# A change to a kernel

A Trainium2 kernel in raw Bass. Each change is traced through the code before it is run; then its result is given, and at the end why.

## The inputs

From the reference program:

~~~python
kernel_name = 'mk_prb_d2_jaxref_r8_fa9b73'
~~~

The reference program's inputs, by name, type and shape:

~~~text
L0_attn_x: float32 [4, 1024, 128]
L0_attn_Wqkv: float32 [128, 384]
L0_attn_bqkv: float32 [384]
L0_attn_Wout: float32 [128, 128]
L0_attn_bout: float32 [128]
L0_ffn_wqkv: float32 [24, 128]
L0_ffn_w1: float32 [8, 704, 128]
L0_ffn_w2: float32 [8, 128, 352]
L1_attn_W_in: float32 [128, 512]
L1_attn_conv_k: float32 [4, 128, 256]
L1_attn_conv_b: float32 [256]
L1_attn_W_x: float32 [256, 96]
L1_attn_W_dt: float32 [64, 256]
L1_attn_b_dt: float32 [256]
L1_attn_A_log: float32 [256, 16]
L1_attn_D: float32 [256]
L1_attn_W_out: float32 [256, 128]
L1_ffn_w_gate: float32 [352, 128]
L1_ffn_w_up: float32 [352, 128]
L1_ffn_w_down: float32 [128, 352]
~~~

## The kernel

This version passes the check below. Parts that the changes do not touch are left out, as marked.

~~~python
from contextlib import ExitStack
import numpy as np
import concourse.bass as bass
from concourse import mybir
F32 = mybir.dt.float32
BF16 = mybir.dt.bfloat16
I32 = mybir.dt.int32
U32 = mybir.dt.uint32
ALU = mybir.AluOpType
ACT = mybir.ActivationFunctionType
AX = mybir.AxisListType
P = 128
B, N = 4, 1024
TILES = N // P
HALF = N // 2
HEADS, DH = 16, 8
BAND = 64
NPAD = N + 2 * BAND
SETS = 4
HPS = HEADS // SETS
EXPERTS, F = 8, 352
CH = [(0, 128), (128, 128), (256, 96)]
DI, NST, DTR, TAPS = 256, 16, 64, 4
BLK = 16
# ... lines 25 to 29 left out
def program(nc, x, Wqkv, bqkv, Wout, bout, wr, w1, w2, W_in, conv_k, conv_b, W_x, W_dt, b_dt, A_log, Dp, W_out,
# ... lines 31 to 33 left out
    with ExitStack() as ctx:
# ... lines 35 to 40 left out
        wqkv_s = sb("wqkv_s", [P, 3 * P])
        wout_s = sb("wout_s", [P, SETS, P])
        wrT = sb("wrT", [P, 3 * EXPERTS])
        win_s = sb("win_s", [P, 2 * DI])
        conv_s = sb("conv_s", [P, TAPS, DI])
        wdt_in = sb("wdt_in", [P, 2, DTR])
        wbc_in = sb("wbc_in", [P, 2, 3, 2 * NST])
        wdt_s = sb("wdt_s", [DTR, DI])
# ... lines 49 to 57 left out
        bqk = sb("bqk", [P, 2])
        bv_b = sb("bv_b", [P, P])
        bo_b = sb("bo_b", [P, P])
        cb_s = sb("cb_s", [P, 2])
        bdt_s = sb("bdt_s", [P, 2])
# ... lines 63 to 66 left out
        one_s = sb("one_s", [P, 1])
        x0 = sb("x0", [P, TILES, P])
        x1 = sb("x1", [P, TILES, P])
        xq = sb("xq", [P, TILES, P])
        xnT = sb("xnT", [P, NPAD])
        qs = [sb(f"qs{s}", [P, HPS, N], BF16) for s in range(2)]
        ks = [sb(f"ks{s}", [P, HPS, NPAD], BF16) for s in range(2)]
        vaug = sb("vaug", [P, TILES + 1, HEADS, DH + 1])
# ... lines 75 to 77 left out
        delta = sb("delta", [P, 2, N])
        du = sb("du", [P, 2, N])
        bcp = sb("bcp", [96, N], BF16)
# ... lines 81 to 108 left out
        with ExitStack() as sec:
            x_in = sb("x_in", [P, TILES, P], F32, sec)
            xn = [sb(f"xn{k}", [P, TILES, P], F32, sec) for k in range(2)]
            xnT1 = sb("xnT1", [P, N], F32, sec)
# ... lines 113 to 116 left out
            xs = [sb(f"xs{g}", [P, TAPS - 1 + N], F32, sec) for g in range(2)]
            dtr = sb("dtr", [DTR, N], F32, sec)
            bc = sb("bc", [96, N], F32, sec)
            bch = sb("bch", [96, N], BF16, sec)
            tqx = sb("tqx", [P, N], F32, sec)
            full = sb("full", [P, N], F32, sec)
# ... lines 123 to 125 left out
            pr = sb("pr", [P, TILES, EXPERTS, EXPERTS], F32, sec)
# ... lines 127 to 132 left out
            amx = sb("amx", [P, TILES * P // BLK], F32, sec)
            rix = sb("rix", [P, TILES * P // BLK], F32, sec)
# ... lines 135 to 147 left out
        def bank(i, n=1):
            return ps[:, i:i + n, :].rearrange("p a b -> p (a b)")
        S = {name: sem(name) for name in SIGNALS}
# ... lines 151 to 172 left out
        def quantise(dve, chain, src, v, t, am, ri, n, least):
            v3 = v.rearrange("p (n k) -> p n k", k=BLK)
            src3 = src.rearrange("p (n k) -> p n k", k=BLK)
            am3, ri3 = am.unsqueeze(2).broadcast_to([P, n, BLK]), ri.unsqueeze(2).broadcast_to([P, n, BLK])
            chain(dve.tensor_reduce(am, src3, AX.X, ALU.max, apply_absolute_value=True))
            chain(dve.tensor_scalar(am, am, 1.0 / 6.0, least, ALU.mult, ALU.max))
            chain(dve.reciprocal(ri, am))
            chain(dve.tensor_tensor(v3, src3, ri3, ALU.mult))
            chain(dve.tensor_scalar(t.bitcast(I32), v.bitcast(I32), 0x7F800000, None, ALU.bitwise_and))
            chain(dve.tensor_scalar(t, t, 1.0, 1.5 * 2.0 ** 22, ALU.max, ALU.mult))
            chain(dve.scalar_tensor_tensor(out=v, in0=v, scalar=1.0 - 2.0 ** -24, in1=t, op0=ALU.mult, op1=ALU.add))
            chain(dve.tensor_tensor(v, v, t, ALU.subtract))
            chain(dve.tensor_tensor(v3, v3, am3, ALU.mult))
        @block.sync
        def _(sp):
            ctx.enter_context(nc.allow_non_contiguous_dma(reason="biases and per-channel constants, a few KB"))
            n = 0
            for dst, src in (
                (wqkv_s[:, :], Wqkv), (win_s[:, :], W_in), (conv_s[:, :, :], conv_k.rearrange("t i o -> i t o")),
                (wdt_in[:, :, :], W_x[:, 0:DTR].rearrange("(h p) c -> p h c", p=P)),
                (wdt_s[:, :], W_dt), (wo2_s[:, :, :], W_out.rearrange("(h p) c -> p h c", p=P)),
                (bqk[:, :], bqkv[0:2 * P].rearrange("(a p) -> p a", p=P)),
                (bv_b[:, :], bqkv[2 * P:3 * P].unsqueeze(0).broadcast_to([P, P])),
                (bo_b[:, :], bout.unsqueeze(0).broadcast_to([P, P])),
                (cb_s[:, :], conv_b.rearrange("(a p) -> p a", p=P)), (bdt_s[:, :], b_dt.rearrange("(a p) -> p a", p=P)),
# ... lines 198 to 204 left out
            ) + tuple((wbc_in[:, :, r, :], W_x[:, DTR:].rearrange("(h p) c -> p h c", p=P)) for r in range(3)):
# ... lines 206 to 208 left out
            for h in range(HPS):
                sp.dma_start(wout_s[32 * h:32 * h + DH, :, :], Wout.rearrange("(s h c) n -> h c s n", h=HPS, c=DH)[h]).then_inc(S["w_in"], 16)
# ... lines 211 to 223 left out
            for s in range(2):
                k3 = ks[s]
                sp.dma_start(qs[s][R_VALID:R_VALID + 1, :, :], ones_row[0:1, 0:HPS * N].rearrange("o (h t) -> o h t", h=HPS)).then_inc(S["rowdma"], 16)
# ... lines 227 to 230 left out
            def stack(a, s):
                for j in range(3):
                    src = parts_d[a, j, s * HPS * DH:(s + 1) * HPS * DH, :].rearrange("(h c) t -> c h t", c=DH)
                    for r in range(3):
                        row = (j * 3 + r if a == 0 else r * 3 + j) * DH
                        dst = qs[s % 2][row:row + DH, :, :] if a == 0 else ks[s % 2][row:row + DH, :, BAND:BAND + N]
# ... lines 237 to 289 left out
        def _(pool):
# ... lines 291 to 303 left out
            c(pool.affine_select(out=mask_q[:, :], in_=mask_q[:, :], compare_op=ALU.is_ge, fill=NEG, base=2 * BAND,
# ... lines 305 to 312 left out
            c(pool.memset(one_s[:, :], 1.0))
# ... lines 314 to 319 left out
            c(pool.memset(xnT[:, :], 0.0))
            c(pool.memset(vaug[:, :, :, DH:DH + 1], 1.0))
# ... lines 322 to 328 left out
            pool.memset(r3[:, :, 0:BAND], NEG)
            pool.memset(r3[:, :, BAND + N:NPAD], NEG).then_inc(S["rowset"], 1)
            for name, k in CREDIT.items():
                pool.sem_inc(S[name], k)
            def C(b0, b1):
# ... lines 334 to 336 left out
                if b0 is not None:
                    for a in range(2):
                        pool.wait_ge(S["hi_r"], b0 * 2 + a + 1)
                        pool.tensor_tensor(rest[:, :], full[:, :], part[:, 0, :], ALU.subtract).then_inc(S["rest1_r"], 1)
                        pool.wait_ge(S["mid_r"], b0 * 2 + a + 1)
                        pool.tensor_tensor(part[:, 2, :], rest[:, :], part[:, 1, :], ALU.subtract).then_inc(S["lo_r"], 1)
                    pool.wait_ge(S["lo_r"], b0 * 2 + 2)
            def M(b0, b1):
                if b1 is None:
                    return
                with pool.Fori(0, 2) as tb:
                    w = b1 * 2 + tb
                    def product(n_, g):
# ... lines 350 to 353 left out
                        pool.tensor_tensor(dBu[g][n_ % 2][:, :], du[:, g, bass.ds(tb * HALF, HALF)], bs[n_ % 2][:, :], ALU.mult)\
                            .then_inc(S["dBu_r"], 1)
                    def pair(e, g):
# ... lines 357 to 359 left out
                        pool.tensor_tensor(hcs[g][:, :], hc[g][0][:, :], hc[g][1][:, :], ALU.add).then_inc(S["hcs_r"], 1)
# ... lines 361 to 376 left out
        def _(act):
            act.wait_ge(S["w_in"], 16 * N_W)
            act.activation(A_s[:, :, :], al_s[:, :, :], ACT.Exp).then_inc(S["a_neg"], 1)
            for e in range(EXPERTS):
                for k in range(3):
                    act.wait_ge(S["st_tr"], 9 * e + 3 * k + 3)
                    o = bank(3 * (e % 2) + k)
                    if k < 2:
                        act.copy(w1T[:, e, k * F:(k + 1) * F], o[:, 0:F]).then_inc(S["st_cp"], 1)
                    else:
                        act.copy(w2T[:, e, 0:2, :], o[:, 0:2 * P].rearrange("p (c h) -> p c h", c=2))
                        act.copy(w2T[0:96, e, 2, :], o[0:96, 2 * P:3 * P]).then_inc(S["st_cp"], 1)
            act.wait_ge(S["wg_t"], 7)
            act.copy(wguT[:, :], ps[:, 6:8, 0:F]).then_inc(S["wg_c"], 1)
# ... lines 391 to 393 left out
            act.copy(wrT[:, :], bank(1)[:, 0:24]).then_inc(S["wg_c"], 1)
            def C(b0, b1):
                if b1 is not None:
                    act.wait_ge(S["ln1"], b1 + 1)
                    act.activation(std[1][:, :], mv[1][:, :, 1], ACT.Sqrt, bias=eps_s[:, :]).then_inc(S["std1_r"], 1)
                if b0 is not None:
                    act.wait_ge(S["ln0"], b0 + 1)
                    act.activation(std[0][:, :], mv[0][:, :, 1], ACT.Sqrt, bias=eps_s[:, :]).then_inc(S["std0_r"], 1)
                if b1 is not None:
                    for h in range(2):
                        act.wait_ge(S["xnT1_p"], b1 * 2 + h + 1)
                        act.copy(xnT1[:, h * HALF:(h + 1) * HALF], bank(h)).then_inc(S["xnT1_r"], 1)
# ... lines 406 to 442 stand in the diff
                        if b0 is None:
                            return
                        v = (b0 * 2 + tb) * 24 + k
                        m = CH[k % 3][1]
                        act.wait_ge(S["a_p"], v + 1)
                        act.wait_ge(S["h_r"], nth("h_r", v - 2))
                        act.activation(sa[k % 2][0:m, :], bank(k % 2)[0:m, :], ACT.Tanh, scale=0.5).then_inc(S["sa_r"], 1)
                    def b_copy(n_):
                        if b1 is None:
                            return
# ... lines 453 to 455 left out
                        act.copy(bs[n_ % 2][:, :], bank(4)).then_inc(S["bb_r"], 1)
                    def decay(n_, g):
# ... lines 458 to 462 left out
                        act.activation(dA[g][n_ % 2][:, :], delta[:, g, bass.ds(tb * HALF, HALF)], ACT.Exp,
                                       scale=A_s[:, g, n_:n_ + 1]).then_inc(S["dA_r"], 1)
# ... lines 465 to 479 left out
            def T(b0, b1):
                def minus_max(s):
                    v = b0 * SETS + s
                    act.wait_ge(S["nmT_p"], nth("nmT_p", v))
                    act.wait_ge(S["mp_out"], v * 16 + 1)
                    act.copy(nmT[:, :], bank(5).bitcast(BF16)[0:3 * HPS, :]).then_inc(S["nmT_r"], 1)
                def probs(s, i, par):
                    w = (b0 * SETS + s) * TILES + i
                    act.wait_ge(S["s2_p"], w + 1)
                    act.wait_ge(S["pv_p"], nth("pv_p", w - 2))
                    act.activation(pt[par][:, :, :, :], bank(2 * par, 2), ACT.Exp, scale=float(DH) ** -0.5).then_inc(S["p_r"], 1)
                def first_pass(s):
                    if b1 is None:
                        return
                    for i in range(TILES):
                        j, f = i % 2, b1 * TILES + i
                        if s == 0:
                            act.wait_ge(S["xqT_p"], nth("xqT_p", f))
                            act.wait_ge(S["gu_p"], nth("gu_p", f - 2))
                            act.copy(xqT[j][:, :], bank(5)[:, j * P:(j + 1) * P]).then_inc(S["xqT_r"], 1)
                            act.wait_ge(S["gu_p"], nth("gu_p", f))
                            act.wait_ge(S["hb_r"], nth("hb_r", f - 2))
                            act.activation(tg[j][:, :], bank(6)[:, 0:F], ACT.Tanh, scale=0.5).then_inc(S["tg_r"], 1)
                        else:
                            act.wait_ge(S["hqT_p"], nth("hqT_p", f))
                            act.wait_ge(S["dn_p"], nth("dn_p", f - 2))
                            act.copy(hqT[j][:, 0:2, :], bank(5 - j)[:, 0:2 * P].rearrange("p (c t) -> p c t", c=2))
                            act.copy(hqT[j][0:96, 2, :], bank(5 - j)[0:96, 2 * P:3 * P]).then_inc(S["hqT_r"], 1)
                def gather(s, half):
                    act.wait_ge(S["pv_p"], nth("pv_p", (b0 * SETS + s) * TILES + 4 * half + 3))
                    act.copy(att[:, s, half * HALF:(half + 1) * HALF], bank(4 + half)).then_inc(S["o_c"], 1)
# ... lines 511 to 527 left out
        def _(pe):
# ... lines 529 to 538 left out
            pe.wait_ge(S["q_w"], 18)
            for k in range(2):
                for c, (f0, m) in enumerate(CH):
                    pe.transpose(bank(6 + k)[:, f0:f0 + m], stg_s[0:m, 3 * k + c, :], ident[0:m, 0:m]).then_inc(S["wg_t"], 1)
            pe.wait_ge(S["st_cp"], 3 * EXPERTS)
            pe.transpose(bank(1)[:, 0:24], wr_s[:, :], ident[0:24, 0:24]).then_inc(S["wg_t"], 1)
            for c, (f0, m) in enumerate(CH):
                pe.transpose(bank(0)[0:m, c * P:(c + 1) * P], std_s[:, f0:f0 + m], ident[:, :]).then_inc(S["wg_t"], 1)
            pe.wait_ge(S["wg_c"], 3)
            def turn(k, name):
                for h in range(2):
                    for i in range(4):
# ... lines 551 to 616 stand in the diff
                        if b0 is None:
                            return
                        v = (b0 * 2 + tb) * 24 + k
                        f0, m = CH[k % 3]
                        if gate:
                            pe.wait_ge(S["h_r"], nth("h_r", v - 1))
                        else:
                            pe.wait_ge(S["h1_r"], nth("h1_r", v - 2))
                        pe.matmul(bank(2 if gate else k % 2)[0:m, :], w1T[:, k // 3, gate * F + f0:gate * F + f0 + m],
                                  xnT[:, bass.ds(tb * HALF + BAND, HALF)], start=True, stop=True).then_inc(S["g_p" if gate else "a_p"], 1)
                    def down(e, s):
# ... lines 628 to 630 left out
                        if s == 0:
                            pe.wait_ge(S["h_r"], nth("h_r", 3 * v + 2))
                            pe.wait_ge(S["o_r"], nth("o_r", v - 1))
# ... lines 634 to 636 left out
                        if s == 3:
                            t.then_inc(S["o_p"], 1)
                    def spread(n_, which):
# ... lines 640 to 646 left out
                        pe.matmul(bank(4 + which), sel[:, which * NST + n_:which * NST + n_ + 1].broadcast_to([96, P]),
                                  bcp[:, bass.ds(tb * HALF, HALF)], start=True, stop=True).then_inc(S["cc_p" if which else "bb_p"], 1)
# ... lines 649 to 654 left out
                    if b1 is not None:
                        pe.wait_ge(S["yg_r"], nth("yg_r", (b1 * 2 + tb) * 2 - 1))
# ... lines 657 to 687 left out
            def T(b0, b1):
                def scores_q(s, i):
# ... lines 690 to 694 left out
                    pe.wait_ge(S["max_r"], nth("max_r", w - 2))
# ... lines 696 to 703 left out
                    t.then_inc(S["s1_p"], 1)
                def gate_turn(i):
                    f = b1 * TILES + i
                    pe.wait_ge(S["xqT_r"], nth("xqT_r", f - 2))
                    pe.transpose(bank(5)[:, (i % 2) * P:(i % 2 + 1) * P], xq[:, i, :], ident[:, :]).then_inc(S["xqT_p"], 1)
                def gate_up(i):
                    f = b1 * TILES + i
                    pe.wait_ge(S["xqT_r"], nth("xqT_r", f))
                    pe.wait_ge(S["hb_r"], nth("hb_r", f - 1))
                    for k in range(2):
                        t = pe.matmul(bank(6 + k)[:, 0:F], xqT[i % 2][:, :], wguT[:, k * F:(k + 1) * F], start=True, stop=True)
                    t.then_inc(S["gu_p"], 1)
                def down_turn(i):
                    f = b1 * TILES + i
                    pe.wait_ge(S["hqT_r"], nth("hqT_r", f - 2))
                    for c, (f0, m) in enumerate(CH):
                        t = pe.transpose(bank(5 - i % 2)[0:m, c * P:(c + 1) * P], hb[:, i, f0:f0 + m], ident[:, :])
                    t.then_inc(S["hqT_p"], 1)
                def down(i):
                    f = b1 * TILES + i
                    pe.wait_ge(S["hqT_r"], nth("hqT_r", f))
# ... lines 725 to 730 left out
                    t.then_inc(S["dn_p"], 1)
                def first_pass(s):
                    if s >= 2 and b0 is not None:
                        pe.wait_ge(S["stack_in"], b0 * 16 * 72 + 16 * 18 * (s + 1))
                        pe.wait_ge(S["p_r"], nth("p_r", (b0 * SETS + 1) * TILES + TILES - 1))
                        pe.wait_ge(S["o_c"], nth("o_c", (b0 * SETS + 1) * 2 + 1))
# ... lines 737 to 751 left out
                def turn_max(s):
# ... lines 753 to 755 left out
                    if b1 is not None and s in (0, 2):
                        name = "xqT_r" if s == 0 else "hqT_r"
                        pe.wait_ge(S[name], nth(name, b1 * TILES + TILES - 1))
                    pe.wait_ge(S["nmT_r"], nth("nmT_r", v - 1))
                    pe.wait_ge(S["nm_lo"], v + 1)
# ... lines 761 to 763 left out
                    t.then_inc(S["nmT_p"], 1)
                def second_pass(s):
# ... lines 766 to 768 left out
                    def scores_k(i):
                        pe.wait_ge(S["p_r"], nth("p_r", base + i - 2))
# ... lines 771 to 776 left out
                        t.then_inc(S["s2_p"], 1)
                    def values(i):
                        o = bank(4 + i // 4)
                        if i % 4 == 0:
                            pe.wait_ge(S["o_c"], nth("o_c", (b0 * SETS + s) * 2 + i // 4 - 2))
                            pe.matmul(o, identb[:, :], zerob[:, :], start=True, stop=True, skip_group_check=True)
                        pe.wait_ge(S["p_r"], nth("p_r", base + i))
                        for j in range(2):
                            for h in range(HPS):
                                t = pe.matmul(o[32 * h:32 * h + DH + 1, (i % 4) * P:(i % 4 + 1) * P], vaug[:, i + j, s * HPS + h, :],
# ... lines 787 to 789 left out
                    pe.wait_ge(S["max_r"], nth("max_r", (b0 * SETS + s // 2 * 2 + 1) * TILES + TILES - 1))
                    if b1 is not None and s == 2:
                        pe.wait_ge(S["hqT_r"], nth("hqT_r", b1 * TILES + TILES - 1))
# ... lines 793 to 805 left out
                if b0 is not None:
                    pe.wait_ge(S["att_r"], nth("att_r", (b0 + 1) * 2 * SETS - 1))
                    for h in range(2):
# ... lines 809 to 812 left out
                        t.then_inc(S["wo_p"], 1)
            sections(pe, M, T, C)
        @block.vector
        def _(dve):
            qn = 0
            def wchain(ins):
                nonlocal qn
                qn += 1
                ins.then_inc(S["q_w"], 1)
                dve.wait_ge(S["q_w"], qn)
            for c in (2, 5):
                dve.memset(stg_s[96:P, c, :], 0.0).then_inc(S["stz"], 1)
            dve.wait_ge(S["stz"], 2)
            dve.wait_ge(S["w_in"], 16 * N_W)
            gu = stg_s[:, :, :].rearrange("p c d -> p (c d)")
            quantise(dve, wchain, gu, gu, tw[:, :], am_w[:, :], ri_w[:, :], 48, 1e-12)
            quantise(dve, wchain, std_s[:, :], std_s[:, :], tw[:, 0:F], am_w[:, 0:F // BLK], ri_w[:, 0:F // BLK], F // BLK, 1e-12)
            assert qn == 18
            dve.wait_ge(S["a_neg"], 1)
            dve.tensor_scalar(A_s[:, :, :], A_s[:, :, :], -1.0, None, ALU.mult).then_inc(S["a_neg"], 1)
# ... lines 833 to 840 left out
            def C(b0, b1):
                link0, n0 = chain("link0", None if b0 is None else b0 * N_LINK0)
                link1, n1 = chain("link1", None if b1 is None else b1 * N_LINK1)
                def spread_of(k, src, name, at):
                    for i in range(TILES):
                        t = dve.bn_stats(stats[:, i, :], src[:, i, :])
                    (link1 if k else link0)(t)
# ... lines 848 to 852 left out
                def normalise(k, src, at):
                    dve.wait_ge(S[f"std{k}_r"], at + 1)
                    (link1 if k else link0)(dve.reciprocal(rstd[k][:, :], std[k][:, :]))
                    for i in range(TILES):
                        t = dve.tensor_scalar(xn[k][:, i, :], src[:, i, :], mv[k][:, i, 0:1], rstd[k][:, i:i + 1], ALU.subtract, ALU.mult)
                    t.then_inc(S[f"xn{k}_r"], 1)
                def split(a):
                    dve.wait_ge(S["full_r"], b0 * 2 + a + 1)
                    dve.tensor_copy(part[:, 0, :], full[:, :]).then_inc(S["hi_r"], 1)
                    dve.wait_ge(S["rest1_r"], b0 * 2 + a + 1)
                    dve.tensor_copy(part[:, 1, :], rest[:, :]).then_inc(S["mid_r"], 1)
# ... lines 864 to 867 left out
                    spread_of(0, x_in, "ln0", b0)
                if b1 is not None:
                    normalise(1, x0, b1)
                    for g in range(2):
                        t = dve.memset(xs[g][:, 0:TAPS - 1], 0.0)
                    t.then_inc(S["xs_pad"], 1)
                if b0 is not None:
                    normalise(0, x_in, b0)
                    if b1 is not None:
                        dve.wait_ge(S["x1_r"], b1 + 1)
# ... lines 878 to 912 stand in the diff
                    sh = [P, TILES, EXPERTS, EXPERTS]
                    rq = rt[:, :, 0:8].unsqueeze(3).broadcast_to(sh)
                    rk = rt[:, :, 8:16].unsqueeze(2).broadcast_to(sh)
                    rv = rt[:, :, 16:24].unsqueeze(2).broadcast_to(sh)
                    mx, num, dn = r64
# ... lines 918 to 924 stand in the diff
                    link0(dve.tensor_reduce(dn[:, :, :], pr[:, :, :, :], AX.X, ALU.add))
                    link0(dve.tensor_tensor(pr[:, :, :, :], pr[:, :, :, :], rv, ALU.mult))
                    link0(dve.tensor_reduce(num[:, :, :], pr[:, :, :, :], AX.X, ALU.add))
                    link0(dve.reciprocal(dn[:, :, :], dn[:, :, :]))
                    link0(dve.tensor_tensor(num[:, :, :], num[:, :, :], dn[:, :, :], ALU.mult))
                    settle(dve)
                    for i in range(TILES):
                        t = dve.max(top[:, i, :], num[:, i, :])
                    link0(t)
                    settle(dve)
                    for i in range(TILES):
                        t = dve.max_index(topi[:, i, :], top[:, i, :], num[:, i, :])
# ... lines 937 to 942 stand in the diff
                    link0(dve.tensor_tensor(pw[2][:, :], pw[0][:, :], pw[1][:, :], ALU.mult))
                    s3 = [P, TILES, EXPERTS]
                    io = iota8[:, :].unsqueeze(1).broadcast_to(s3)
                    link0(dve.tensor_tensor(score[:, :, :], io, topf[:, :, 0:1].broadcast_to(s3), ALU.is_equal))
                    link0(dve.tensor_tensor(eqs[:, :, :], io, topf[:, :, 1:2].broadcast_to(s3), ALU.is_equal))
# ... lines 948 to 960 stand in the diff
                if b1 is not None:
                    dve.memset(carry[:, :, :], 0.0).then_inc(S["carry_r"], 1)
                settle(dve)
                with dve.Fori(0, 2) as tb:
                    def hidden(k):
                        if b0 is None:
                            return
                        v = (b0 * 2 + tb) * 24 + k
                        m = CH[k % 3][1]
                        dve.wait_ge(S["sa_r"], v + 1)
                        dve.scalar_tensor_tensor(out=sa[k % 2][0:m, :], in0=sa[k % 2][0:m, :], scalar=1.0, in1=bank(k % 2)[0:m, :],
                                                 op0=ALU.add, op1=ALU.mult).then_inc(S["h1_r"], 1)
                    def times_g(k):
# ... lines 974 to 977 left out
                        dve.wait_ge(S["h1_r"], nth("h1_r", v))
                        dve.wait_ge(S["g_p"], v + 1)
                        if k % 3 == 0 and e >= 2:
                            dve.wait_ge(S["o_p"], (b0 * 2 + tb) * EXPERTS + e - 1)
                        dve.tensor_tensor(hT[e % 2][0:m, k % 3, :], sa[k % 2][0:m, :], bank(2)[0:m, :], ALU.mult).then_inc(S["h_r"], 1)
                    def gather(e):
# ... lines 984 to 986 left out
                        dve.wait_ge(S["o_p"], v + 1)
                        dve.wait_ge(S["o_r"], nth("o_r", v - 1))
                        for s in range(4):
                            xa = x0[:, bass.ds(tb * 4 + s, 1), :].rearrange("p o d -> p (o d)")
                            t = dve.scalar_tensor_tensor(out=xa, in0=bank(3)[:, s * P:(s + 1) * P],
                                                         scalar=score[:, bass.ds(tb * 4 + s, 1), e], in1=xa, op0=ALU.mult, op1=ALU.add)
                        t.then_inc(S["o_r"], 1)
                    def scan(n_, g):
# ... lines 995 to 998 left out
                        dve.wait_ge(S["dA_r"], 2 * t + g + 1)
                        dve.wait_ge(S["dBu_r"], nth("dBu_r", 2 * t + g))
                        dve.tensor_tensor_scan(hs[g][:, :], dA[g][n_ % 2][:, :], dBu[g][n_ % 2][:, :], carry[:, g, n_:n_ + 1],
                                               ALU.mult, ALU.add).then_inc(S["h_s"], 1)
                    def times_c(n_, g):
# ... lines 1004 to 1010 left out
                        dve.tensor_tensor(hc[g][n_ % 2][:, :], hs[g][:, :], bank(5), ALU.mult).then_inc(S["hc_r"], 1)
                        dve.tensor_copy(carry[:, g, n_:n_ + 1], hs[g][:, HALF - 1:HALF]).then_inc(S["carry_r"], 1)
                    if b1 is not None:
                        dve.wait_ge(S["carry_r"], b1 * (4 * NST + 1) + tb * (2 * NST) + 1)
# ... lines 1015 to 1033 left out
                    if b1 is not None:
                        w = b1 * 2 + tb
                        dve.wait_ge(S["y_p"], nth("y_p", 2 * (w * EXPERTS + EXPERTS - 1) + 1))
                        for g in range(2):
                            uh = u[:, g, bass.ds(tb * HALF, HALF)]
                            dve.scalar_tensor_tensor(out=uh, in0=uh, scalar=D_s[:, g:g + 1], in1=bank(6 + g), op0=ALU.mult, op1=ALU.add)\
                                .then_inc(S["yy_r"], 1)
                            dve.wait_ge(S["yy_r"], w * 2 + g + 1)
                            dve.tensor_tensor(uh, uh, sres[:, g, bass.ds(tb * HALF, HALF)], ALU.mult).then_inc(S["yg_r"], 1)
                if b0 is not None:
                    dve.wait_ge(S["o_r"], nth("o_r", b0 * 2 * EXPERTS + 2 * EXPERTS - 1))
                if b1 is not None:
                    dve.wait_ge(S["yg_r"], nth("yg_r", b1 * 4 + 3))
            def T(b0, b1):
                def maxima(s, i, j):
# ... lines 1049 to 1051 left out
                    dve.wait_ge(S["s1_p"], w + 1)
                    o = negmax[:, i, :] if isinstance(i, int) else negmax[:, bass.ds(i, 1), :].rearrange("p o h -> p (o h)")
                    dve.tensor_reduce(o, bank(2 * j, 2).rearrange("p (h k) -> p h k", h=HPS), AX.X, ALU.max,
                                      negate=True).then_inc(S["max_r"], 1)
                def first_pass(s):
# ... lines 1057 to 1063 left out
                    for i in range(TILES):
                        f = b1 * TILES + i
                        maxima(s, i, i % 2)
                        if s == 0:
                            dve.wait_ge(S["tg_r"], f + 1)
                            dve.scalar_tensor_tensor(out=tgg[:, :], in0=tg[i % 2][:, :], scalar=1.0, in1=bank(6)[:, 0:F],
                                                     op0=ALU.add, op1=ALU.mult).then_inc(S["tgg_r"], 1)
                            dve.wait_ge(S["tgg_r"], f + 1)
                            dve.tensor_tensor(hb[:, i, :], tgg[:, :], bank(7)[:, 0:F], ALU.mult).then_inc(S["hb_r"], 1)
                        else:
                            dve.wait_ge(S["dn_p"], nth("dn_p", f))
                            dve.tensor_tensor(res[:, i, :], x1[:, i, :], bank(6 + i % 2)[:, 0:P], ALU.add).then_inc(S["res_r"], 1)
                def split_max(s):
# ... lines 1077 to 1079 left out
                    dve.wait_ge(S["max_r"], nth("max_r", v * TILES + TILES - 1))
                    dve.wait_ge(S["nmT_p"], nth("nmT_p", v - 1))
                    dve.tensor_copy(nmp[:, :, 0, :], negmax[:, :, :]).then_inc(S["nm_hi"], 1)
                    dve.wait_ge(S["nm_hi"], v + 1)
                    dve.tensor_tensor(nmr[:, :, :], negmax[:, :, :], nmp[:, :, 0, :], ALU.subtract).then_inc(S["nm_rest"], 1)
# ... lines 1085 to 1087 left out
                    dve.tensor_tensor(nmp[:, :, 2, :], nmr[:, :, :], nmp[:, :, 1, :], ALU.subtract).then_inc(S["nm_lo"], 1)
                def second_pass(s):
                    if b0 is None and (b1 is None or s > 1):
                        return
                    for half in range(2):
                        if b1 is not None and s < 2:
                            i = 4 * s + 2 * half
                            link, _ = chain("q_h", (b1 * 4 + i // 2) * 9)
                            dve.wait_ge(S["hb_r"], nth("hb_r", b1 * TILES + i + 1))
                            hf = hb[:, i:i + 2, :].rearrange("p o d -> p (o d)")
                            quantise(dve, link, hf, hf, tq[:, :], amax[:, :], rinv[:, :], 2 * F // BLK, 2e-12)
                        if b0 is not None:
                            v = (b0 * SETS + s) * 2 + half
                            o = att[:, s, half * HALF:(half + 1) * HALF]
                            link, _ = chain("den_r", v * 3)
                            dve.wait_ge(S["o_c"], nth("o_c", v))
                            dve.wait_ge(S["att_r"], nth("att_r", v - 1))
                            link(dve.transpose(turned[:, :], o))
                            link(dve.reciprocal(rden[:, :], turned[:, :].rearrange("p (b c) -> p b c", c=32)[:, :, DH]))
                            link(dve.transpose(turned[:, :].rearrange("p (b c) -> p b c", c=32),
                                               rden[:, :].unsqueeze(2).broadcast_to([P, HALF // 32, 32])))
                            dve.tensor_tensor(o, o, turned[:, :], ALU.mult).then_inc(S["att_r"], 1)
# ... lines 1110 to 1116 left out
                if b0 is not None:
                    for h in range(2):
                        dve.wait_ge(S["wo_p"], b0 * 2 + h + 1)
                        xa = x0[:, 4 * h:4 * h + 4, :]
                        dve.tensor_tensor(xa, xa, bank(h).rearrange("p (i d) -> p i d", i=4), ALU.add).then_inc(S["x0_r"], 1)
                    dve.wait_ge(S["x0_r"], b0 * 2 + 2)
            sections(dve, M, T, C)
N_W = 26
N_CST = 20
N_LINK0 = 20
N_LINK1 = 17
CREDIT = {"pv_p": 2, "p_r": 2, "max_r": 2, "att_r": 2, "o_c": 2, "nmT_p": 1, "nmT_r": 1, "mp_out": 1, "xqT_r": 2, "gu_p": 2, "hb_r": 2,
          "hqT_r": 2, "dn_p": 2, "res_r": 2, "h1_r": 2, "h_r": 2, "o_r": 1, "bb_r": 1, "hc_r": 2, "hcs_r": 2, "y_p": 2,
          "yg_r": 2, "dBu_r": 4, "h_s": 4}
SIGNALS = (
    "std0_r", "std1_r", "xn0_r", "xn1_r", "link0", "link1", "q_h", "den_r", "g_p", "a_p", "cc_p", "bb_p",
# ... lines 1133 to 1142 stand in the diff
        'L1_attn_W_in', 'L1_attn_conv_k', 'L1_attn_conv_b', 'L1_attn_W_x', 'L1_attn_W_dt', 'L1_attn_b_dt', 'L1_attn_A_log',
        'L1_attn_D', 'L1_attn_W_out', 'L1_ffn_w_gate', 'L1_ffn_w_up', 'L1_ffn_w_down']
def kernel(**inputs):
    import concourse.bacc as bacc
    from concourse.bass_utils import run_bass_kernel_spmd
    nc = bacc.Bacc("TRN2", target_bir_lowering=False, num_devices=1)
    arrays, args = {}, []
    for name in _INS:
        a = np.ascontiguousarray(inputs[name])
        arrays[f"in_{name}"] = a
        args.append(nc.dram_tensor(f"in_{name}", a.shape, mybir.dt.from_np(a.dtype), kind="ExternalInput").ap())
    args.append(nc.dram_tensor("out_0", (B, N, P), F32, kind="ExternalOutput").ap())
# ... lines 1155 to 1157 left out
~~~

## The check

Each version is built for the chip and then run in the instruction-level simulator with its race detector on. The run must end, and the outputs must be finite and agree with the reference within bounds. A version can fail by a data race, a semaphore race, a deadlock, NaN or inf, wrong values, a read of memory that it has not written, or a refusal by the build. The simulator fills memory that was never written with NaN and refuses most reads of bytes that still belong to an earlier tile.

## Change 1, to the kernel above

~~~diff
--- before.py
+++ after.py
@@ -406,37 +406,43 @@
                     for g in range(2):
                         act.wait_ge(S["in_p"], b1 * 4 + g + 1)
                         act.copy(xs[g][:, TAPS - 1:TAPS - 1 + N], bank(2 + 2 * g, 2)).then_inc(S["in_r"], 1)
+                if b0 is not None:
+                    for h in range(2):
+                        act.wait_ge(S["xnT_p"], b0 * 2 + h + 1)
+                        act.copy(xnT[:, BAND + h * HALF:BAND + (h + 1) * HALF], bank(h)).then_inc(S["xnT_r"], 1)
+                if b1 is not None:
                     for g in range(2):
                         act.wait_ge(S["in_p"], b1 * 4 + 3 + g)
                         act.activation(sres[:, g, :], bank(6 if g == 0 else 2, 2), ACT.Silu).then_inc(S["in_r"], 1)
-                if b0 is not None:
-                    for h in range(2):
-                        act.wait_ge(S["xnT_p"], b0 * 2 + h + 1)
-                        act.copy(xnT[:, BAND + h * HALF:BAND + (h + 1) * HALF], bank(h)).then_inc(S["xnT_r"], 1)
-                if b1 is not None:
-                    for g in range(2):
+                for g in range(2):
+                    if b1 is not None:
                         act.wait_ge(S["conv_p"], b1 * 2 + g + 1)
                         act.activation(u[:, g, :], bank(4 + 2 * g, 2), ACT.Silu, bias=cb_s[:, g:g + 1]).then_inc(S["u_r"], 1)
-                if b0 is not None:
-                    act.wait_ge(S["qk_p"], b0 * 2 + 1)
-                    act.activation(full[:, :], bank(2, 2), ACT.Identity, bias=bqk[:, 0:1]).then_inc(S["full_r"], 1)
+                    if b0 is not None and g == 0:
+                        act.wait_ge(S["qk_p"], b0 * 2 + 1)
+                        act.activation(full[:, :], bank(2, 2), ACT.Identity, bias=bqk[:, 0:1]).then_inc(S["full_r"], 1)
                 if b1 is not None:
                     act.wait_ge(S["dbc_p"], b1 * 2 + 1)
                     act.copy(dtr[:, :], bank(4, 2)[0:DTR, :]).then_inc(S["dbc_r"], 1)
-                    act.wait_ge(S["dbc_p"], b1 * 2 + 2)
-                    act.copy(bc[:, :], bank(6, 2)[0:96, :]).then_inc(S["dbc_r"], 1)
-                    act.wait_ge(S["z_r"], b1 * 2 + 2)
-                    act.activation(delta[:, :, :], delta[:, :, :], ACT.Exp).then_inc(S["sp_r"], 1)
-                    act.wait_ge(S["sp_r"], b1 * 2 + 1)
-                    act.activation(delta[:, :, :], delta[:, :, :], ACT.Ln, bias=one_s[:, :]).then_inc(S["sp_r"], 1)
-                if b0 is not None:
+                if b0 is not None:
+                    act.wait_ge(S["rexp_i"], b0 + 1)
+                    act.activation(pr[:, :, :, :], pr[:, :, :, :], ACT.Exp).then_inc(S["rexp_o"], 1)
                     act.wait_ge(S["qk_p"], b0 * 2 + 2)
                     act.wait_ge(S["part_out"], b0 * 32 + 16)
                     act.activation(full[:, :], bank(0, 2), ACT.Identity, bias=bqk[:, 1:2]).then_inc(S["full_r"], 1)
-                    act.wait_ge(S["rexp_i"], b0 + 1)
-                    act.activation(pr[:, :, :, :], pr[:, :, :, :], ACT.Exp).then_inc(S["rexp_o"], 1)
+                if b1 is not None:
+                    for g in range(2):
+                        act.wait_ge(S["z_r"], b1 * 2 + g + 1)
+                        act.activation(delta[:, g, :], delta[:, g, :], ACT.Exp).then_inc(S["sp_r"], 1)
+                    act.wait_ge(S["dbc_p"], b1 * 2 + 2)
+                    act.copy(bc[:, :], bank(4, 2)[0:96, :]).then_inc(S["dbc_r"], 1)
+                if b0 is not None:
                     act.wait_ge(S["two_i"], b0 + 1)
                     act.activation(pw[0][:, :], pw[0][:, :], ACT.Exp).then_inc(S["two_o"], 1)
+                if b1 is not None:
+                    for g in range(2):
+                        act.wait_ge(S["sp_r"], b1 * 4 + g + 1)
+                        act.activation(delta[:, g, :], delta[:, g, :], ACT.Ln, bias=one_s[:, :]).then_inc(S["sp_r"], 1)
             def M(b0, b1):
                 with act.Fori(0, 2) as tb:
                     def half_silu(k):
@@ -551,66 +557,78 @@
                         t = pe.transpose(bank(h)[:, i * P:(i + 1) * P], xn[k][:, 4 * h + i, :], ident[:, :])
                     t.then_inc(S[name], 1)
             def C(b0, b1):
+                def in_proj(g):
+                    if g == 3:
+                        pe.wait_ge(S["in_r"], b1 * 4 + 1)
+                    for h in range(2):
+                        t = pe.matmul(bank((2, 4, 6, 2)[g] + h), win_s[:, g * P:(g + 1) * P], xnT1[:, h * HALF:(h + 1) * HALF],
+                                      start=True, stop=True)
+                    t.then_inc(S["in_p"], 1)
+                def conv(g):
+                    pe.wait_ge(S["in_r"], b1 * 4 + 2 + g)
+                    for h in range(2):
+                        for k in range(TAPS):
+                            t = pe.matmul(bank(4 + 2 * g + h), conv_s[:, k, g * P:(g + 1) * P],
+                                          xs[g][:, k + h * HALF:k + h * HALF + HALF], start=(k == 0), stop=(k == TAPS - 1))
+                    t.then_inc(S["conv_p"], 1)
+                def to_heads(a):
+                    for h in range(2):
+                        t = pe.matmul(bank(2 - 2 * a + h), wqkv_s[:, a * P:(a + 1) * P], xnT[:, BAND + h * HALF:BAND + (h + 1) * HALF],
+                                      start=True, stop=True)
+                    t.then_inc(S["qk_p"], 1)
                 if b1 is not None:
                     pe.wait_ge(S["xn1_r"], b1 + 1)
                     turn(1, "xnT1_p")
                     pe.wait_ge(S["xnT1_r"], b1 * 2 + 2)
-                    for g in range(4):
-                        if g == 3:
-                            pe.wait_ge(S["in_r"], b1 * 4 + 1)
-                        for h in range(2):
-                            t = pe.matmul(bank((2, 4, 6, 2)[g] + h), win_s[:, g * P:(g + 1) * P], xnT1[:, h * HALF:(h + 1) * HALF],
-                                          start=True, stop=True)
-                        t.then_inc(S["in_p"], 1)
+                    for g in range(3):
+                        in_proj(g)
                 if b0 is not None:
                     pe.wait_ge(S["xn0_r"], b0 + 1)
                     turn(0, "xnT_p")
                 if b1 is not None:
+                    in_proj(3)
                     pe.wait_ge(S["xs_pad"], b1 + 1)
-                    for g in range(2):
-                        pe.wait_ge(S["in_r"], b1 * 4 + 2 + g)
-                        for h in range(2):
-                            for k in range(TAPS):
-                                t = pe.matmul(bank(4 + 2 * g + h), conv_s[:, k, g * P:(g + 1) * P],
-                                              xs[g][:, k + h * HALF:k + h * HALF + HALF], start=(k == 0), stop=(k == TAPS - 1))
-                        t.then_inc(S["conv_p"], 1)
-                    pe.wait_ge(S["in_r"], b1 * 4 + 4)
+                    conv(0)
                 if b0 is not None:
                     pe.wait_ge(S["xnT_r"], b0 * 2 + 2)
-                    for a in range(2):
-                        for h in range(2):
-                            t = pe.matmul(bank(2 - 2 * a + h), wqkv_s[:, a * P:(a + 1) * P], xnT[:, BAND + h * HALF:BAND + (h + 1) * HALF],
-                                          start=True, stop=True)
-                        t.then_inc(S["qk_p"], 1)
+                    if b1 is not None:
+                        pe.wait_ge(S["in_r"], b1 * 4 + 4)
+                    to_heads(0)
+                if b1 is not None:
+                    conv(1)
+                if b0 is not None:
+                    for i in range(TILES):
+                        t = pe.matmul(bank(0)[:, i * 24:(i + 1) * 24], xnT[:, BAND + i * P:BAND + (i + 1) * P], wrT[:, :], start=True, stop=True)
+                    t.then_inc(S["rt_p"], 1)
+                    pe.matmul(bank(1)[:, 0:P], xnT[:, N:N + P], wqkv_s[:, 2 * P:3 * P], start=True, stop=True).then_inc(S["v_p"], 1)
                 if b1 is not None:
                     pe.wait_ge(S["u_r"], b1 * 2 + 2)
                     for h in range(2):
                         for g in range(2):
                             t = pe.matmul(bank(4 + h)[0:DTR, :], wdt_in[:, g, :], u[:, g, h * HALF:(h + 1) * HALF], start=(g == 0), stop=(g == 1))
                     t.then_inc(S["dbc_p"], 1)
+                if b0 is not None:
+                    pe.wait_ge(S["rt_r"], b0 + 1)
+                    pe.wait_ge(S["v_r"], b0 * 3 + 1)
+                    to_heads(1)
+                    pe.wait_ge(S["full_r"], b0 * 2 + 1)
+                if b1 is not None:
+                    pe.wait_ge(S["dbc_r"], b1 * 2 + 1)
+                    for g in range(2):
+                        for h in range(2):
+                            t = pe.matmul(bank((6, 2)[g] + h), wdt_s[:, g * P:(g + 1) * P], dtr[:, h * HALF:(h + 1) * HALF], start=True, stop=True)
+                        t.then_inc(S["dt_p"], 1)
                     for h in range(2):
                         for g in range(2):
-                            t = pe.matmul(bank(6 + h)[0:96, :], wbc_in[:, g, :, :].rearrange("p r c -> p (r c)"), u[:, g, h * HALF:(h + 1) * HALF],
+                            t = pe.matmul(bank(4 + h)[0:96, :], wbc_in[:, g, :, :].rearrange("p r c -> p (r c)"), u[:, g, h * HALF:(h + 1) * HALF],
                                           start=(g == 0), stop=(g == 1))
                     t.then_inc(S["dbc_p"], 1)
-                if b0 is not None:
-                    pe.wait_ge(S["full_r"], b0 * 2 + 1)
+                    pe.wait_ge(S["z_r"], b1 * 2 + 1)
+                if b0 is not None:
                     for j in range(TILES):
-                        t = pe.matmul(bank(2 + j // 4)[:, (j % 4) * P:(j % 4 + 1) * P], xnT[:, j * P:(j + 1) * P], wqkv_s[:, 2 * P:3 * P],
+                        t = pe.matmul(bank(6 + j // 4)[:, (j % 4) * P:(j % 4 + 1) * P], xnT[:, j * P:(j + 1) * P], wqkv_s[:, 2 * P:3 * P],
                                       start=True, stop=True)
                     t.then_inc(S["v_p"], 1)
-                if b1 is not None:
-                    pe.wait_ge(S["dbc_r"], b1 * 2 + 2)
-                    for g in range(2):
-                        for h in range(2):
-                            t = pe.matmul(bank(4 + 2 * g + h), wdt_s[:, g * P:(g + 1) * P], dtr[:, h * HALF:(h + 1) * HALF], start=True, stop=True)
-                        t.then_inc(S["dt_p"], 1)
-                if b0 is not None:
-                    pe.wait_ge(S["full_r"], b0 * 2 + 2)
-                    for i in range(TILES):
-                        t = pe.matmul(bank(0)[:, i * 24:(i + 1) * 24], xnT[:, BAND + i * P:BAND + (i + 1) * P], wrT[:, :], start=True, stop=True)
-                    t.then_inc(S["rt_p"], 1)
-                    pe.matmul(bank(1)[:, 0:P], xnT[:, N:N + P], wqkv_s[:, 2 * P:3 * P], start=True, stop=True).then_inc(S["v_p"], 1)
             def M(b0, b1):
                 with pe.Fori(0, 2) as tb:
                     def up(k, gate):
@@ -878,35 +896,14 @@
                         dve.wait_ge(S["xn1_r"], b1 + 1)
                     dve.tensor_tensor(x0[:, :, :], x_in[:, :, :], bo_b[:, :].unsqueeze(1).broadcast_to([P, TILES, P]), ALU.add)\
                         .then_inc(S["x0_in"], 1)
+                if b1 is not None:
+                    nb = TILES * P // BLK
+                    dve.wait_ge(S["xn1_r"], b1 + 1)
+                    quantise(dve, link1, xn[1][:, :, :].rearrange("p i d -> p (i d)"), xq[:, :, :].rearrange("p i d -> p (i d)"),
+                             tqx[:, :], amx[:, :], rix[:, :], nb, 1e-12)
+                bv3 = bv_b[:, :].rearrange("p (h c) -> p h c", h=HEADS).unsqueeze(1)
+                if b0 is not None:
                     split(0)
-                if b1 is not None:
-                    bcr = tqx[0:96, :]
-                    dve.wait_ge(S["dbc_r"], b1 * 2 + 2)
-                    link1(dve.tensor_copy(bch[:, :], bc[:, :]))
-                    link1(dve.tensor_copy(bcp[0:32, :], bch[0:32, :]))
-                    link1(dve.tensor_tensor(bcr, bc[:, :], bch[:, :], ALU.subtract))
-                    link1(dve.tensor_copy(bch[:, :], bcr))
-                    link1(dve.tensor_copy(bcp[32:64, :], bch[32:64, :]))
-                    link1(dve.tensor_tensor(bcp[64:96, :], tqx[64:96, :], bch[64:96, :], ALU.subtract))
-                bv3 = bv_b[:, :].rearrange("p (h c) -> p h c", h=HEADS).unsqueeze(1)
-                if b0 is not None:
-                    dve.wait_ge(S["v_p"], b0 * 2 + 1)
-                    for k in range(2):
-                        dve.tensor_tensor(vaug[:, 4 * k:4 * k + 4, :, 0:DH], bank(2 + k).rearrange("p (j h c) -> p j h c", j=4, h=HEADS),
-                                          bv3.broadcast_to([P, 4, HEADS, DH]), ALU.add).then_inc(S["v_r"], 1)
-                if b1 is not None:
-                    for g in range(2):
-                        dve.wait_ge(S["dt_p"], b1 * 2 + g + 1)
-                        dve.tensor_scalar(delta[:, g, :], bank(4 + 2 * g, 2), bdt_s[:, g:g + 1], 20.0, ALU.add, ALU.min).then_inc(S["z_r"], 1)
-                if b0 is not None:
-                    split(1)
-                if b1 is not None:
-                    dve.wait_ge(S["sp_r"], b1 * 2 + 2)
-                    dve.tensor_scalar(delta[:, :, :], delta[:, :, :], 0.001, 0.1, ALU.max, ALU.min).then_inc(S["dl_r"], 1)
-                    dve.wait_ge(S["dl_r"], b1 + 1)
-                    for g in range(2):
-                        dve.tensor_tensor(du[:, g, :], delta[:, g, :], u[:, g, :], ALU.mult).then_inc(S["du_r"], 1)
-                if b0 is not None:
                     dve.wait_ge(S["rt_p"], b0 + 1)
                     dve.tensor_copy(rt[:, :, :], bank(0)[:, 0:TILES * 24].rearrange("p (i c) -> p i c", i=TILES)).then_inc(S["rt_r"], 1)
                     dve.wait_ge(S["rt_r"], b0 + 1)
@@ -918,7 +915,7 @@
                     link0(dve.tensor_tensor(pr[:, :, :, :], rq, rk, ALU.mult))
                     link0(dve.tensor_reduce(mx[:, :, :], pr[:, :, :, :], AX.X, ALU.max))
                     dve.tensor_tensor(pr[:, :, :, :], pr[:, :, :, :], mx[:, :, :].unsqueeze(3).broadcast_to(sh), ALU.subtract).then_inc(S["rexp_i"], 1)
-                    dve.wait_ge(S["v_p"], b0 * 2 + 2)
+                    dve.wait_ge(S["v_p"], b0 * 2 + 1)
                     dve.tensor_tensor(vaug[:, TILES:TILES + 1, :, 0:DH], bank(1)[:, 0:P].rearrange("p (j h c) -> p j h c", j=1, h=HEADS),
                                       bv3, ALU.add).then_inc(S["v_r"], 1)
                     dve.wait_ge(S["rexp_o"], b0 + 1)
@@ -937,6 +934,12 @@
                     link0(t)
                     link0(dve.tensor_copy(topf[:, :, :], topi[:, :, :]))
                     dve.tensor_tensor(pw[0][:, :], top[:, :, 1], top[:, :, 0], ALU.subtract).then_inc(S["two_i"], 1)
+                if b1 is not None:
+                    for g in range(2):
+                        dve.wait_ge(S["dt_p"], b1 * 2 + g + 1)
+                        dve.tensor_scalar(delta[:, g, :], bank((6, 2)[g], 2), bdt_s[:, g:g + 1], 20.0, ALU.add, ALU.min).then_inc(S["z_r"], 1)
+                if b0 is not None:
+                    split(1)
                     dve.wait_ge(S["two_o"], b0 + 1)
                     link0(dve.tensor_scalar(pw[1][:, :], pw[0][:, :], 1.0, 2.0, ALU.add, ALU.mult))
                     link0(dve.reciprocal(pw[1][:, :], pw[1][:, :]))
@@ -948,13 +951,31 @@
                     link0(dve.tensor_tensor(score[:, :, :], score[:, :, :], pw[1][:, :].unsqueeze(2).broadcast_to(s3), ALU.mult))
                     link0(dve.tensor_tensor(eqs[:, :, :], eqs[:, :, :], pw[2][:, :].unsqueeze(2).broadcast_to(s3), ALU.mult))
                     link0(dve.tensor_tensor(score[:, :, :], score[:, :, :], eqs[:, :, :], ALU.add))
+                if b1 is not None:
+                    bcr = tqx[0:96, :]
+                    dve.wait_ge(S["dbc_r"], b1 * 2 + 2)
+                    link1(dve.tensor_copy(bch[:, :], bc[:, :]))
+                    link1(dve.tensor_copy(bcp[0:32, :], bch[0:32, :]))
+                    link1(dve.tensor_tensor(bcr, bc[:, :], bch[:, :], ALU.subtract))
+                    link1(dve.tensor_copy(bch[:, :], bcr))
+                    link1(dve.tensor_copy(bcp[32:64, :], bch[32:64, :]))
+                    link1(dve.tensor_tensor(bcp[64:96, :], tqx[64:96, :], bch[64:96, :], ALU.subtract))
+                if b0 is not None:
+                    dve.wait_ge(S["v_p"], b0 * 2 + 2)
+                    for k in range(2):
+                        dve.tensor_tensor(vaug[:, 4 * k:4 * k + 4, :, 0:DH], bank(6 + k).rearrange("p (j h c) -> p j h c", j=4, h=HEADS),
+                                          bv3.broadcast_to([P, 4, HEADS, DH]), ALU.add).then_inc(S["v_r"], 1)
+                if b1 is not None:
+                    for g in range(2):
+                        dve.wait_ge(S["sp_r"], b1 * 4 + 3 + g)
+                        dve.tensor_scalar(delta[:, g, :], delta[:, g, :], 0.001, 0.1, ALU.max, ALU.min).then_inc(S["dl_r"], 1)
+                        dve.wait_ge(S["dl_r"], b1 * 2 + g + 1)
+                        dve.tensor_tensor(du[:, g, :], delta[:, g, :], u[:, g, :], ALU.mult).then_inc(S["du_r"], 1)
+                if b0 is not None:
                     dve.wait_ge(S["x0_in"], b0 + 1)
                     dve.wait_ge(S["v_r"], b0 * 3 + 3)
                     assert n0[0] == N_LINK0, n0
                 if b1 is not None:
-                    nb = TILES * P // BLK
-                    quantise(dve, link1, xn[1][:, :, :].rearrange("p i d -> p (i d)"), xq[:, :, :].rearrange("p i d -> p (i d)"),
-                             tqx[:, :], amx[:, :], rix[:, :], nb, 1e-12)
                     dve.wait_ge(S["du_r"], b1 * 2 + 2)
                     assert n1[0] == N_LINK1, n1
             def M(b0, b1):
@@ -1133,10 +1154,10 @@
     "settled", "section", "w_in", "cst", "st_tr", "rowset", "pad", "rowdma", "stack_in", "x_in", "hi_r", "mid_r",
     "lo_r", "part_out", "nmT_r", "mp_out", "mp_in", "pv_p", "res_r", "o_out", "x1_r", "rest1_r", "bb_r", "h_s",
     "dBu_r", "hc_r", "y_p", "hcs_r", "a_neg", "st_cp", "wg_t", "wg_c", "ln1", "ln0", "xnT1_p", "xnT1_r", "in_p",
-    "in_r", "xnT_p", "xnT_r", "conv_p", "u_r", "qk_p", "full_r", "dbc_p", "dbc_r", "z_r", "sp_r", "rexp_i",
-    "rexp_o", "two_i", "two_o", "h_r", "sa_r", "dA_r", "nmT_p", "s2_p", "p_r", "xqT_p", "gu_p", "xqT_r", "hb_r",
-    "tg_r", "hqT_p", "dn_p", "hqT_r", "o_c", "q_w", "xs_pad", "v_p", "dt_p", "rt_p", "h1_r", "o_r", "o_p", "yg_r",
-    "max_r", "s1_p", "nm_lo", "att_r", "wo_p", "stz", "x0_in", "v_r", "dl_r", "du_r", "rt_r", "carry_r", "yy_r",
+    "in_r", "xnT_p", "xnT_r", "conv_p", "u_r", "qk_p", "full_r", "dbc_p", "dbc_r", "rexp_i", "rexp_o", "z_r",
+    "sp_r", "two_i", "two_o", "h_r", "sa_r", "dA_r", "nmT_p", "s2_p", "p_r", "xqT_p", "gu_p", "xqT_r", "hb_r",
+    "tg_r", "hqT_p", "dn_p", "hqT_r", "o_c", "q_w", "xs_pad", "rt_p", "v_p", "rt_r", "v_r", "dt_p", "h1_r", "o_r",
+    "o_p", "yg_r", "max_r", "s1_p", "nm_lo", "att_r", "wo_p", "stz", "x0_in", "dl_r", "du_r", "carry_r", "yy_r",
     "tgg_r", "nm_hi", "nm_rest", "nm_mid", "x0_r",
 )
 _INS = ['L0_attn_x', 'L0_attn_Wqkv', 'L0_attn_bqkv', 'L0_attn_Wout', 'L0_attn_bout', 'L0_ffn_wqkv', 'L0_ffn_w1', 'L0_ffn_w2',
~~~

### Trace

1. The hunks in order.
 - ACT `C`: the `xnT` copies move before the `sres` Silu. `full` (a=0) sits between the two `u` activations. `rexp` Exp moves ahead of `full` (a=1). `delta` Exp and Ln are split per g, with `sp_r` now 4 per batch. `bc` is read from `bank(4, 2)`.
 - PE `C`: helpers `in_proj`, `conv`, `to_heads`. Router and the last v tile go before `to_heads(1)`, dt goes to banks 6 and 2, bc to banks 4-5, the eight v tiles to banks 6-7.
 - DVE `C`: `quantise` of `xn[1]` moves to the front. The router precedes `split(1)`, bc splitting and v come later, and `dl_r` counts two per batch.
 - SIGNALS: names reordered only.

2. PE order with both batches: turn(1) to banks 0-1; in_proj 0, 1, 2 to 2-3, 4-5, 6-7; turn(0) to 0-1; in_proj(3) to 2-3; conv(0) to 4-5; to_heads(0) to 2-3; conv(1) to 6-7; router to 0 and v to 1; dtr to 4-5; to_heads(1) to 0-1; dt to 6-7 and 2-3; bc to 4-5; v to 6-7.

3. `in_r` counts. ACT copies xs[0] (1) and xs[1] (2), then sres g=0 from bank 6 (3) and g=1 from bank 2 (4). `in_proj(3)` waits `b1 * 4 + 1`, so banks 2-3 are read out. conv(0) waits +2: xs[1] copied frees banks 4-5, and xs[0] is done. conv(1) waits +3: sres[0] has left banks 6-7. to_heads(0) waits +4, after sres[1] has left bank 2. turn(0) needs banks 0-1 free of the `xnT1` copies, closed by `pe.wait_ge(S["xnT1_r"], b1 * 2 + 2)`.

4. `in_p` on ACT: xs waits 1 and 2; sres waits `b1 * 4 + 3 + g`, that is 3 (bank 6) and 4 (bank 2). The increments follow g=0..3 in PE order. ACT waits `xnT_p` before sres, and PE issues turn(0) before in_proj(3), needing `xn0_r` from DVE. DVE reaches normalise(0) after normalise(1) with no need of sres. No cycle.

5. Router and v on banks 0-1: PE passed `xnT_r` at `b0 * 2 + 2`, so both ACT copies are out. The router's eight matmuls each use start=True on disjoint 24-column slices of bank 0 and nothing accumulates, so clearing bits harms nothing. The stationary is xnT [128,128], moving is `wrT[:, :]` of 24 columns. `xnT[:, N:N + P]` covers columns 1024..1151; BAND+N = 1088, so columns 1088..1151 are the zero pad. The operands are the removed lines' own.

6. to_heads(1) to banks 0-1 waits `rt_r` at b0+1 and `v_r` at `b0 * 3 + 1`. DVE increments `v_r` first for the tile in bank 1 (waiting `v_p` at `b0 * 2 + 1`), then twice for banks 6-7: three per batch, and the first is now the bank 1 one. `v_p` has the same order: the last tile first, then the eight. `rt` is read from bank 0 by the `rt_r` copy. Both banks are clear.

7. dtr to banks 4-5 waits `u_r` at +2: both u activations are done, so banks 4-7 are read out. dt waits `dbc_r` at +1 (dtr copied, banks 4-5 free). dt g=0 uses bank 6, whose last reader is u[1]; g=1 uses bank 2, whose reader is `full` a=0, guarded by `full_r` at `b0 * 2 + 1`. When b0 is None bank 2 was last read by sres[1], issued on ACT before the u activations. Does `u_r` order that? ACT is strict FIFO by the Trainium skill's tensor-engine page, but the PE has no wait on `in_r` at +4 in that branch: the removed `pe.wait_ge(S["in_r"], b1 * 4 + 4)` stood in the b1 block and the new one is inside `if b0 is not None`. The chain to check: sres[1] increments in_r to 4; then u[0], u[1] and the dtr copy run behind it on ACT, each with its own increment. PE waits `u_r`=2 and `dbc_r`=1, later instructions of the same in-order engine. conv(1) waits only +3.

8. Is later completion on ACT enough for the detector? The printed code has same-engine cases where an increment covers earlier instructions: `act.copy(w2T[:, e, 0:2, :], ...)` carries none and the next carries `st_cp`; likewise the `hqT` pair, whose first copy out of a bank is released to PE by the second copy's `hqT_r`. In DVE, `gather` does eight banks' reads with only the last `then_inc`. So a completion covers earlier instructions on that engine in the model that accepts this code; the skill's tensor-engine page calls the ACT queue strict FIFO. Closed by `pe.wait_ge(S["dbc_r"], b1 * 2 + 1)`.

9. bc to banks 4-5 after `dbc_r`=1: dtr is out. ACT copies bc on `dbc_p`=2 from `bank(4, 2)`. v tiles to banks 6-7 wait `z_r` at `b1 * 2 + 1`: z g=0 has read bank 6-7. When b1 is None, banks 6-7 carry nothing in this section. z g=1 reads `bank(2, 2)` = banks 2-3, as PE writes. What follows C in PE must be behind z and v: DVE ends C with `v_r` +3 and `du_r` +2, both after z; the `sections` barrier lies in left-out lines.

10. Deadlock walk, both present. ACT: full a=0 → u[1] → dtr copy → wait `rexp_i` → pr Exp → wait `qk_p`+2 and `part_out` → full a=1 → z_r → Exp per g → bc copy → two_i → Ln. DVE: quantise → split(0) → rt → pr → rexp_i → v → rexp_o → ... two_i → dt_p → z → split(1) (waits `full_r`=2) → two_o → bc → v → delta.
 - `full` a=1 needs `qk_p`=2: needs rt_r and v_r=1, both early on DVE. It also needs `part_out` at `b0 * 32 + 16`, from the SP queue after split(0)'s pieces; pool's `lo_r` comes from `rest1_r` and `mid_r`, behind `full` a=0, which is earlier on ACT.
 - z needs dt_p, which needs dbc_r=1 and full_r=1: both earlier on ACT. DVE `split(1)` needs full_r=2, needing nothing from z.
 - two_o needs ACT past z_r waits (z issued before split(1)) and the bc copy, whose `dbc_p`=2 comes after dt on PE, without a wait on DVE. v needs z_r=1. Ln needs sp_r. No cycle.
 split(0) waits `rest1_r`, given by pool after `hi_r`; the pool body needs only `hi_r` and `mid_r`.

11. `sp_r`: Exp g=0,1 give 4b+1, 4b+2; Ln waits `b1 * 4 + g + 1`, giving 4b+3, 4b+4; DVE waits `b1 * 4 + 3 + g`. All increments are ACT's in order. `z_r` waits +1 and +2 match. `dl_r` is two per batch with `b1 * 2 + g + 1`. Does anyone else wait on `dl_r` or `sp_r`? The printed C and M lines show `du_r` only; pool's product reads `du`, and ACT's `decay` reads `delta` with lines left out (458 to 462). A stale `dl_r` threshold there would be smaller than the new count, and DVE finishes `du_r` +2 before the section end.

12. `link1` order: the N_LINK1 sum is spread_of and normalise parts plus quantise 9 plus 6 for bc. The counts only move, 17 in all, and each chain step increments and waits within DVE. `link0` likewise keeps 20.

13. quantise early: it reads `xn[1]`, increments waited by `dve.wait_ge(S["xn1_r"], b1 + 1)`, and writes `xq` and `tqx`. The `xq` readers are T's gate turn, in another section. `tqx` is reused as `bcr`, after the quantise chain's final wait. `x0` is read by normalise(1) before the overwrite, under the unchanged `xn1_r` wait. PE's turn(1) reads `xn[1]`: in `quantise` the src is only read and v is `xq`. No conflict.

14. Remaining buffers. `full` a=1 overwrites `full` while split(0) and pool's subtraction read it; `part_out` follows `lo_r`, hence both. `pr` Exp waits rexp_i. `dtr` and `bc` are rewritten next batch across sections. `bch` rows 64-96 as before. `u` is read by du after `sp_r`, whose ACT order follows `u_r`, and PE's `dbc_p` reads u only. `delta` Exp waits z_r per g, Ln waits its own sp_r: slices are disjoint between halves.
 `vaug` writes start after b0's previous readers in T. `full_r` waits: split(1) waits `b0 * 2 + 2`. Bank 0-1 `full` a=1 reads after PE; PE's next use is later, in the next section, and `split(1)` waits on `full_r` before DVE leaves C.

15. Weighing. Counts, banks and queue order all close. The riskiest new access is dt g=1 into banks 2-3 when b0 is None, covered by `pe.wait_ge(S["dbc_r"], b1 * 2 + 1)` behind sres[1] on ACT; v into banks 6-7 is closed by `z_r`. What stays unseen is the `sections` barrier and any waiter on the changed counts in left-out lines. The forecast is a pass.

Verdict before the run: it passes the check (chance of passing: 80 in 100).

### Result

The version passed the check.

## Why change 1 passed

A near version failed with a data race:

~~~text
RaceCondition: Single-core race (core 0)
READ(xn1) without proper synchronization with prior op WRITE(xn1) which is DVE instruction #2210, but this READ is only synchronized with DVE instructions through #2205.
Prior Instruction I-10581 : DVE TensorScalarPtr out=[dt.float32@xn1_set+512:[[1024, 128], [1, 128]]] in=[dt.float32@x0_set+512:[[1024, 128], [1, 128]], dt.float32@mv1_set+8:[[16, 128], [1, 1]], dt.float32@rstd1_set+4:[[8, 128], [1, 1]]] op0=AluOpType.subtract reverse0=False op1=AluOpType.mult reverse1=False apply_transpose=False is_tensor_scalar_addr=False is_scalar_tensor_tensor=False is_tensor_tensor_scan=False negate_second_output=False 
[cut]
~~~

From that version to this one:

~~~diff
--- before.py
+++ after.py
@@ -899,4 +899,5 @@
                 if b1 is not None:
                     nb = TILES * P // BLK
+                    dve.wait_ge(S["xn1_r"], b1 + 1)
                     quantise(dve, link1, xn[1][:, :, :].rearrange("p i d -> p (i d)"), xq[:, :, :].rearrange("p i d -> p (i d)"),
                              tqx[:, :], amx[:, :], rix[:, :], nb, 1e-12)
~~~

The easiest place to break was the moved `quantise` of `xn[1]`. It now follows `normalise(1)` on DVE, whose eight `tensor_scalar` writes carry one increment, `t.then_inc(S[f"xn{k}_r"], 1)`, on the last. Issue order does not settle the read. The message states the checker's rule, and the Trainium skill's VectorE page agrees: the DRAIN does not make a same-engine read-after-write safe.

`dve.wait_ge(S["xn1_r"], b1 + 1)` before `quantise` keeps it right. The near version differs only by lacking it. Its message pairs a READ of `xn1` with DVE #2210, a write at `xn1_set+512` with `rstd1_set+4`, so tile 4 of `normalise(1)`; the read was synchronized only through #2205. The reading instruction is cut, and is likely `quantise`'s first `tensor_reduce`.

With both batches present, the wait before the `x0` write already covers it, so the exposed section is likely one where `b0` is None. Before the change, `quantise` stood last, behind `dve.wait_ge(S["dbc_r"], b1 * 2 + 2)` and `dt_p`, which follow PE's own wait on `xn1_r`.

The other moves hold too: dt in banks 2-3 is behind `dbc_r` and `full_r`, v in banks 6-7 behind `z_r`.

On a chip. No chip run of this version is shown, and a pass in the simulator leaves that open.

The trace in hindsight. The forecast was right. Step 13 decided the case by quoting the `xn1_r` wait as what closes the early `quantise`; step 15 ranked dt in banks 2-3 as riskier, and the near run shows that the `xn[1]` read was the live hazard.

One false step: step 8, "`gather` does eight banks' reads". The M `gather` runs `for s in range(4)`, four reads of the single `bank(3)`. Its conclusion stands.

Step 12's link0 count of 20 was not fully added up; the assert in the passing build settles it. Steps 9, 11 and 14 leaned on left-out lines: the `sections` barrier, `decay`'s waits and the `part_out` order. The pass settles those doubts for the simulator only.

To carry over. When a block is moved earlier on VectorE, check that each operand written by the same engine still has a semaphore wait in every branch, including those where another batch's wait is absent, since waits further down may have ordered it transitively.
